# A change to a kernel

A Trainium2 kernel in raw Bass. Each change is traced through the code before it is run; then its result is given, and at the end why.

## The inputs

From the reference program:

~~~python
kernel_name = 'mk_prb_d1_jaxref_r4_a417ac'
_drawn_inputs = setup_inputs
def setup_inputs(seed: int=0):
    np.random.seed(seed)
    _w = jnp.asarray
    def _L0_attn_setup():
        import jax, jax.numpy as jnp
        import numpy as np
        D_MODEL = 256
        N_HEAD = 16
        HEAD_DIM = D_MODEL // N_HEAD
        key = jax.random.key(seed)
        k1, k2, k3 = jax.random.split(key, 3)
        x = jax.random.normal(k1, (2, 512, D_MODEL), dtype=jnp.float32)
        w_in = jax.random.normal(k2, (3 * D_MODEL, D_MODEL), dtype=jnp.float32) * (1.0 / np.sqrt(D_MODEL))
        w_out = jax.random.normal(k3, (D_MODEL, D_MODEL), dtype=jnp.float32) * (1.0 / np.sqrt(D_MODEL))
        return {'x': x, 'w_in': w_in, 'w_out': w_out}
    _L0_attn_in = _L0_attn_setup()
    def _L0_ffn_setup():
        import jax, jax.numpy as jnp
        import numpy as np
        DIM = 256
        def _reference_tuple_inner(x, W_r, W_k, W_v, mu_r, mu_k):
            B, T, C = x.shape
            x_prev = jnp.concatenate([jnp.zeros((B, 1, C), x.dtype), x[:, :-1, :]], axis=1)
            xr = mu_r * x + (1.0 - mu_r) * x_prev
            xk = mu_k * x + (1.0 - mu_k) * x_prev
            r = jax.nn.sigmoid(jnp.einsum('btc,dc->btd', xr, W_r))
            k = jnp.einsum('btc,dc->btd', xk, W_k)
            k_act = jnp.square(jax.nn.relu(k))
            out = r * jnp.einsum('btc,dc->btd', k_act, W_v)
            new_state = x[:, -1, :]
            return (out, new_state)
        key = jax.random.key(seed)
        ks = jax.random.split(key, 6)
        B, T, C = (8, 512, DIM)
        x = jax.random.normal(ks[0], (B, T, C), dtype=jnp.float32)
        s = 1.0 / np.sqrt(C)
        W_r = jax.random.uniform(ks[1], (C, C), jnp.float32, -s, s)
        W_k = jax.random.uniform(ks[2], (C, C), jnp.float32, -s, s)
        W_v = jax.random.uniform(ks[3], (C, C), jnp.float32, -s, s)
        mu_r = jax.random.uniform(ks[4], (C,), jnp.float32)
        mu_k = jax.random.uniform(ks[5], (C,), jnp.float32)
        return {'x': x, 'W_r': W_r, 'W_k': W_k, 'W_v': W_v, 'mu_r': mu_r, 'mu_k': mu_k}
    _L0_ffn_in = _L0_ffn_setup()
    _d = {'L0_attn_x': _L0_attn_in['x'], 'L0_attn_w_in': _L0_attn_in['w_in'], 'L0_attn_w_out': _L0_attn_in['w_out'], 'L0_ffn_W_r': _L0_ffn_in['W_r'], 'L0_ffn_W_k': _L0_ffn_in['W_k'], 'L0_ffn_W_v': _L0_ffn_in['W_v'], 'L0_ffn_mu_r': _L0_ffn_in['mu_r'], 'L0_ffn_mu_k': _L0_ffn_in['mu_k']}
    _x0 = _d['L0_attn_x']
    _d['L0_attn_x'] = jax.random.normal(jax.random.fold_in(jax.random.key(seed), 1), (2, 2048, 256), dtype=_x0.dtype)
    del _x0
    return _d
def setup_inputs(seed=0):
    import zlib
    import numpy as np
    out = dict(_drawn_inputs(seed))
    spreads = {}
    factors = {'L0_ffn_W_r': 3.308, 'L0_ffn_mu_r': 6.652}
    for name, (base, spread) in spreads.items():
        noise = np.random.default_rng([zlib.crc32(name.encode()), seed]).standard_normal(out[name].shape)
        drawn = base * np.exp(spread * noise) if base else spread * noise
        out[name] = jnp.asarray(drawn.astype(out[name].dtype))
    for name, factor in factors.items():
        out[name] = (out[name] * factor).astype(out[name].dtype)
    return out
~~~

## The kernel

This version passes the check below. Parts that the changes do not touch are left out, as marked.

~~~python
from contextlib import ExitStack
import concourse.bass as bass
from concourse import mybir
F32 = mybir.dt.float32
BF16 = mybir.dt.bfloat16
F32R = mybir.dt.float32r
ALU = mybir.AluOpType
ACT = mybir.ActivationFunctionType
AX_X = mybir.AxisListType.X
P = 128
B, T, C = 2, 2048, 256
H, HD = 16, 16
SCALE = 0.25
EPS = 1e-5
CC = C // P
CH = 512
NCH = T // CH
SUB = CH // P
# ... lines 19 to 57 left out
def piece(f):
# ... lines 59 to 61 left out
    return u, j, s, pc, (CH if pc < u else P * (s + 1))
# ... lines 63 to 69 left out
def weighed_columns(u, kt, part):
    q0 = first_query(u, kt)
    if kt == 0 or q0 >= CH // 2:
        return (q0, CH) if part == 1 else None
    return (q0, CH // 2) if part == 0 else (CH // 2, CH)
# ... lines 75 to 101 left out
    at, bank = uses.index((what, which)), bank_of(what, which, G)
# ... lines 103 to 109 left out
def build(nc, x, w_in_t, w_r_t, w_k_t, w_v_t, w_out_t, mu_rk, out):
    parts_d = nc.dram_tensor("parts_d", [2, 2 * B, C, T], F32, kind="Internal").ap()
    vpad_d = nc.dram_tensor("vpad_d", [B * NG, P, NT, GH * HW], F32, kind="Internal").ap()
    ffn_d = nc.dram_tensor("ffn_d", [B * T, C], F32, kind="Internal").ap()
    with ExitStack() as whole:
        ident = whole.enter_context(nc.sbuf_tensor("ident", [P, P], F32))
        w_out_sb = whole.enter_context(nc.sbuf_tensor("w_out_sb", [P, CC, C], F32))
        consts_ready = whole.enter_context(nc.semaphore("consts_ready"))
        ops = Operands(nc, whole, parts_d, vpad_d)
# ... lines 119 to 130 left out
        def sem(name):
            return ctx.enter_context(nc.semaphore(name))
# ... lines 133 to 145 left out
class Operands:
    def __init__(self, nc, ctx, parts_d, vpad_d):
        def sb(name, shape, dt=F32):
            return ctx.enter_context(nc.sbuf_tensor(name, shape, dt))
        def sem(name):
            return ctx.enter_context(nc.semaphore(name))
        self.LOADS = len(Q_PARTS) * 2 * 16
        self.q_op = sb("q_op", [P, 2, GH // 2, T], F32R)
        self.k_op = sb("k_op", [P, 2, GH // 2, T], F32R)
        self.v_sb = sb("v_sb", [P, 2, NT, GH * HW])
        self.after = sb("after", [P, 2, NT, GH, HD])
# ... lines 157 to 178 left out
        self.shift_d = nc.dram_tensor("shift_d", [2, SHIFT_PARTS, 2, GH // 2, CH], F32, kind="Internal").ap()
        self.parts_in = parts_d.rearrange("r (z b) (cc g e j d) t -> r z (b cc) g e d j t", b=B, cc=CC, g=2, e=2, j=GH // 2)
# ... lines 181 to 213 left out
    def load_scores(self, sp, i, p, half):
        cols = slice(half * (T // 2), (half + 1) * (T // 2))
        loaded = (self.front_loaded, self.back_loaded)[half][p]
        for r in range(len(Q_PARTS)):
            for e in range(2):
                rows = slice(e * HALF + r * HD, e * HALF + (r + 1) * HD)
                sp.dma_start(self.q_op[rows, p, :, cols].bitcast(F32),
# ... lines 221 to 223 left out
    def load_chunk(self, sp, c):
        cols = slice(c * CH, (c + 1) * CH)
        for r in range(len(Q_PARTS)):
            for e in range(2):
                rows = slice(e * HALF + r * HD, e * HALF + (r + 1) * HD)
                sp.dma_start(self.q_op[rows, 0, :, cols].bitcast(F32),
# ... lines 230 to 234 left out
    def place_shift(self, sp, p, u, n):
# ... lines 236 to 241 left out
        for part in range(SHIFT_PARTS):
            for e in range(2):
                row = e * HALF + ROWS + part
                sp.dma_start(self.q_op[row:row + 1, p, :, u * CH:(u + 1) * CH].bitcast(F32),
                             self.shift_d[u % 2, part, e].unsqueeze(0)).then_inc(self.shift_loaded[u % 2], 16)
# ... lines 247 to 250 left out
        values = self.v_sb[:, p].rearrange("p t (h w) -> p t h w", w=HW)
        for j in range(NT - 2, -1, -1):
            if j < NT - 2:
                pool.wait_ge(self.after_ready, n * (NT - 1) + NT - 2 - j)
            pool.tensor_tensor(self.after[:, p, j], self.after[:, p, j + 1], values[:, j + 1, :, 0:HD], ALU.add).then_inc(self.after_ready, 1)
    def score_piece(self, pe, ps_m, ring, f, p, base):
        u, j, s, pc, width = piece(f)
        pe.wait_ge(self.piece_reduced, base + f + 1 + MRING - ring)
        q0 = u * CH + s * P
        for e in (1, 0):
            rows = slice(e * HALF, e * HALF + ROWS)
            last = pe.matmul(ps_m[:, f % ring * 2 + e, 0:width], self.q_op[rows, p, j, q0:q0 + P],
                             self.k_op[rows, p, j, pc * CH:pc * CH + width], start=True, stop=(pc < u))
        if pc == u:
            for k in range(2):
                for e in (1, 0):
                    half = slice(e * HALF, (e + 1) * HALF)
                    last = pe.matmul(ps_m[:, f % ring * 2 + e, s * P + k * HALF:width], self.pick16[half, k],
                                     self.mask16[half, k, k * HALF:P], start=False, stop=(k == 1))
        last.then_inc(self.piece_ready, 1)
    def reduce_piece(self, dve, ps_m, ring, f, base):
        u, j, s, pc, width = piece(f)
        dve.wait_ge(self.piece_ready, base + f + 1)
        bank = f % ring * 2
        both = self.part_max[:, u].rearrange("p (e j s) c -> p e j s c", j=GH // 2, s=SUB)[:, :, j, s, pc]
        dve.tensor_reduce(both, ps_m[:, bank:bank + 2, 0:width], AX_X, ALU.max).then_inc(self.piece_reduced, 1)
    def max_step(self, dve, k, u, n, reduced):
        by_head = [self.shift[:, u, :, part].rearrange("p s h -> p h s") for part in range(SHIFT_PARTS)]
        if k == 0:
            dve.wait_ge(self.piece_reduced, reduced + MRING)
            dve.tensor_reduce(self.row_max[:, u].rearrange("p h s -> p (h s)"), self.part_max[:, u, :, 0:u + 2], AX_X,
                              ALU.max).then_inc(self.max_ready, 1)
        if k == 1:
            dve.wait_ge(self.max_ready, n + 1)
            dve.tensor_scalar(by_head[0].bitcast(F32R), self.row_max[:, u], -1.0, None, ALU.mult).then_inc(self.hi_ready, 1)
        if k == 2:
            dve.wait_ge(self.hi_ready, n + 1)
            dve.scalar_tensor_tensor(by_head[1], self.row_max[:, u], -1.0, by_head[0], ALU.mult,
                                     ALU.subtract).then_inc(self.shift_ready, 1)
        if k == 3:
            dve.wait_ge(self.shift_ready, n + 1)
            if n >= 2:
                dve.wait_ge(self.shift_stored, (n - 1) * (P // HW) * 16)
            dve.transpose(self.shift_t[:, u % 2], self.shift[:, u].rearrange("p s r h -> p (s r h)")).then_inc(self.shift_t_ready, 1)
    def after_piece(self, dve, f, n0, base, close):
        for u in range(NCH):
            k = f + 1 - PIECE0[u + 1]
            if k == 0 and close:
                for step in range(MAX_STEPS):
                    self.max_step(dve, step, u, n0 + u, base + PIECE0[u + 1])
            elif 0 <= k < MAX_STEPS and not (u == NCH - 1 or close):
                self.max_step(dve, k, u, n0 + u, base + PIECE0[u + 1])
def stage_tokens(nc, block, x, w_in_t, w_r_t, w_k_t, w_v_t, w_out_t, mu_rk,
                 parts_d, vpad_d, ffn_d, ident, w_out_sb, consts_ready, ops, stores):
    with ExitStack() as ctx:
        def sb(name, shape, dt=F32):
            return ctx.enter_context(nc.sbuf_tensor(name, shape, dt))
        def ps(name, shape):
            return ctx.enter_context(nc.psum_tensor(name, shape, F32))
        def sem(name):
            return ctx.enter_context(nc.semaphore(name))
        w_in_sb = sb("w_in_sb", [P, CC, 3 * C])
        w_r_sb = sb("w_r_sb", [P, CC, C])
        w_k_sb = sb("w_k_sb", [P, CC, C])
        w_v_sb = sb("w_v_sb", [P, CC, C])
        mu = sb("mu", [P, 2, CC])
        one_less_mu = sb("one_less_mu", [P, 2, CC])
        zeros = sb("zeros", [P, CC, 1])
        x_in = sb("x_in", [P, 2, SUB, C])
        stats = sb("stats", [P, SUB, 6])
        mean_var = sb("mean_var", [P, SUB, 2])
        var_eps = sb("var_eps", [P, SUB])
        root = sb("root", [P, SUB])
        inv_root = sb("inv_root", [P, SUB])
        fix = sb("fix", [P, SUB])
        rstd = sb("rstd", [P, SUB])
        xn = sb("xn", [P, SUB, C])
        xn_t = sb("xn_t", [P, CC, CH + 1])
        mixed = sb("mixed", [P, 2, CC, CH])
        parts = sb("parts", [P, 2, 2, 2 * CC, CH])
# ... lines 331 to 336 stand in the diff
        ps_m = ps("ps_pieces", [P, 2, CH])
        w_in_loaded, weights_loaded, mu_loaded = sem("w_in_loaded"), sem("weights_loaded"), sem("mu_loaded")
        x_loaded = [sem("x_loaded0"), sem("x_loaded1")]
        parts_stored, v_stored, ffn_stored, gated_ready = stores.parts_stored, stores.v_stored, stores.ffn_stored, stores.gated_ready
        setup_done, mu_ready = sem("setup_done"), sem("mu_ready")
        stats_ready, aggr_ready, var_ready = sem("stats_ready"), sem("aggr_ready"), sem("var_ready")
        root_ready, newton, rstd_ready = sem("root_ready"), sem("newton"), sem("rstd_ready")
        xn_ready, xt_ready, halo_ready, xn_t_ready = sem("xn_ready"), sem("xt_ready"), sem("halo_ready"), sem("xn_t_ready")
        prev_ready, mixed_ready = sem("prev_ready"), sem("mixed_ready")
        qk_ready, hi_ready, parts_ready = sem("qk_ready"), sem("hi_ready"), sem("parts_ready")
        v_ready, v_pad_ready = sem("v_ready"), sem("v_pad_ready")
# ... lines 348 to 353 stand in the diff
        passed = sem("passed")
        CREDIT, PARTS_STORED, FREE = stores.CREDIT, stores.PARTS, stores.FREE
        @block.sync
        def _(sp):
            def load_chunk(c):
                sp.wait_ge(parts_stored[c % 2], CREDIT + (c // 2 + 1) * PARTS_STORED)
                ops.load_chunk(sp, c)
            def batch(b, last):
                for c in range(NCH):
                    par = c % 2
                    n = b * NCH + c
                    if not (last and c == NCH - 1):
                        sp.wait_ge(ffn_ready, n * 2 + FREE)
                        sp.sem_inc(passed, 1)
                        sp.dma_start(x_in[:, 1 - par], x_tiles[n + 1]).then_inc(x_loaded[1 - par], 16)
                    if c == 1 and not last:
                        ops.place_ones(sp)
                    if c > 0 and not last:
                        load_chunk(c - 1)
                    if last and c == 0:
                        load_chunk(NCH - 1)
                        for i in range(2):
                            sp.wait_ge(v_stored[i], CREDIT + b * (NCH // 2) * SUB * 16)
                        ops.load_values(sp, 0, 0)
                    if n == B * NCH - 1:
                        ops.place_shift(sp, 0, 1, 1)
                    sp.wait_ge(v_pad_ready, (n + 1) * 2)
                    dst = vpad_d.rearrange("(b g) p t f -> b p t g f", b=B)
                    for s in range(SUB):
                        sp.dma_start(dst[b, :, c * SUB + s],
                                     v_pad[:, par, s].rearrange("p (g h) w -> p g (h w)", h=GH)).then_inc(v_stored[par], 16)
                    sp.wait_ge(parts_ready, (n + 1) * 4)
                    for part in range(2):
                        dst = parts_d[part].rearrange("(z b) (cc p) t -> b p z cc t", b=B, p=P)
                        for z in range(2):
                            sp.dma_start(dst[b, :, z, :, c * CH:(c + 1) * CH],
                                         parts[:, par, part, z * CC:(z + 1) * CC]).then_inc(parts_stored[par], 16)
                    if n == B * NCH - 2:
                        ops.place_shift(sp, 0, 0, 0)
                    sp.wait_ge(ffn_ready, n * 2 + 2 + FREE)
                    sp.dma_start(ffn_tiles[n], ffn[:, par]).then_inc(ffn_stored[par], 16)
            sp.dma_start(x_in[:, 0], x_tiles[0]).then_inc(x_loaded[0], 16)
            sp.dma_start(w_in_sb[:], w_in_t.rearrange(by_channel, p=P)).then_inc(w_in_loaded, 16)
            sp.dma_start(mu[:], mu_rk).then_inc(mu_loaded, 16)
            for w, w_sb in ((w_k_t, w_k_sb), (w_r_t, w_r_sb), (w_v_t, w_v_sb), (w_out_t, w_out_sb)):
                sp.dma_start(w_sb[:], w.rearrange(by_channel, p=P)).then_inc(weights_loaded, 16)
            for i in range(2):
                sp.sem_inc(parts_stored[i], CREDIT)
                sp.sem_inc(v_stored[i], CREDIT)
                sp.sem_inc(ffn_stored[i], CREDIT)
            sp.sem_inc(ffn_ready, FREE)
            sp.sem_inc(gate_ready, FREE)
            sp.sem_inc(gated_ready, FREE)
            sp.sem_inc(ops.piece_reduced, MRING)
            for half in range(2):
                sp.sem_inc(ops.shift_loaded[half], ops.SHIFTS)
            for b in range(B):
                batch(b, b == B - 1)
        @block.gpsimd
        def _(pool):
            def batch(b, last):
                for c in range(NCH):
                    par = c % 2
                    n = b * NCH + c
                    if last and c == NCH - 1:
                        ops.add_up_after(pool, 0, 0, 1)
                    pool.wait_ge(relu_ready, n + 1)
                    pool.tensor_tensor(k_act[:], k_act[:], k_act[:], ALU.mult).then_inc(k_act_ready, 1)
                    for half in range(2):
                        tiles = slice(half * 2, half * 2 + 2)
                        pool.wait_ge(gated_ready, FREE + n * 2 + half + 1)
                        pool.tensor_tensor(ffn[:, par, tiles], ffn[:, par, tiles], x_in[:, par, tiles],
                                           ALU.add).then_inc(ffn_ready, 1)
            pool.memset(ident[:], 0.0).then_inc(setup_done, 1)
            pool.memset(zeros[:], 0.0).then_inc(setup_done, 1)
            pool.wait_ge(setup_done, 2)
            pool.affine_select(out=ident[:], in_=ident[:], compare_op=ALU.not_equal, fill=1.0, base=0,
                               pattern=[[-1, P]], channel_multiplier=1).then_inc(consts_ready, 1)
            pool.memset(v_pad[:, :, :, :, HD:HW], 1.0).then_inc(setup_done, 1)
            ops.set_constants(pool)
            for b in range(B):
                batch(b, b == B - 1)
        def token_stats(dve, n, par, loads):
            dve.wait_ge(x_loaded[par], 16 * loads)
            for s in range(SUB):
                dve.bn_stats(stats[:, s], x_in[:, par, s]).then_inc(stats_ready, 1)
            dve.wait_ge(stats_ready, n * SUB + SUB)
            dve.sem_inc(passed, 1)
            for s in range(SUB):
                dve.bn_aggr(mean_var[:, s], stats[:, s]).then_inc(aggr_ready, 1)
            dve.wait_ge(aggr_ready, n * SUB + SUB)
            dve.tensor_scalar(var_eps[:], mean_var[:, :, 1], EPS, None, ALU.add).then_inc(var_ready, 1)
        def normalise_tokens(dve, n, par):
            dve.wait_ge(root_ready, n + 1)
            dve.reciprocal(inv_root[:], root[:]).then_inc(newton, 1)
            dve.wait_ge(newton, n * 4 + 1)
            dve.tensor_tensor(fix[:], inv_root[:], inv_root[:], ALU.mult).then_inc(newton, 1)
            dve.wait_ge(newton, n * 4 + 2)
            dve.tensor_tensor(fix[:], fix[:], var_eps[:], ALU.mult).then_inc(newton, 1)
            dve.wait_ge(newton, n * 4 + 3)
            dve.tensor_scalar(fix[:], fix[:], -0.5, 1.5, ALU.mult, ALU.add).then_inc(newton, 1)
            dve.wait_ge(newton, n * 4 + 4)
            dve.tensor_tensor(rstd[:], inv_root[:], fix[:], ALU.mult).then_inc(rstd_ready, 1)
            dve.wait_ge(rstd_ready, n + 1)
            for s in range(SUB):
                dve.tensor_scalar(xn[:, s], x_in[:, par, s], mean_var[:, s, 0:1], rstd[:, s:s + 1],
# ... lines 460 to 465 stand in the diff
                                      None, ALU.mult).then_inc(prev_ready, 1)
            def mix_tokens(n, z):
                for cc in range(CC):
                    dve.wait_ge(prev_ready, n * 4 + 2 * (1 - z) + cc + 1)
                    dve.scalar_tensor_tensor(mixed[:, z, cc], xn_t[:, cc, 1:CH + 1], mu[:, z, cc:cc + 1],
                                             mixed[:, z, cc], ALU.mult, ALU.add).then_inc(mixed_ready, 1)
            def low_part(n, par, j):
                dve.wait_ge(hi_ready, n * 4 + j + 1)
                dve.scalar_tensor_tensor(parts[:, par, 1, j], ps_qk[:, j % 2], SCALE if j < CC else 1.0,
                                         parts[:, par, 0, j], ALU.mult, ALU.subtract).then_inc(parts_ready, 1)
            def gate_half(n, par, half):
                dve.wait_ge(o_ready, n * 2 + half + 1)
                dve.wait_ge(gate_ready, FREE + n * 2 + half + 1)
                dve.tensor_tensor(ffn[:, par, half * 2:half * 2 + 2], ffn[:, par, half * 2:half * 2 + 2],
                                  ps_qk[:, half].rearrange("p (s c) -> p s c", c=C), ALU.mult).then_inc(gated_ready, 1)
            def batch(b, last):
                def pieces(c, step):
                    for f in pieces_beside_tokens(b * NCH + c, step):
                        ops.reduce_piece(dve, ps_m, 1, f, 0)
                        ops.after_piece(dve, f, 0, 0, False)
                for c in range(NCH):
                    par = c % 2
                    n = b * NCH + c
                    dve.wait_ge(xn_t_ready, n + 1)
                    prev_terms(1)
                    pieces(c, 0)
                    low_part(n, par, 0)
                    prev_terms(0)
                    pieces(c, 1)
                    low_part(n, par, 1)
                    mix_tokens(n, 1)
                    pieces(c, 2)
                    pieces(c, 3)
                    if not (last and c == NCH - 1):
                        token_stats(dve, n + 1, 1 - par, b * 2 + (c + 1) // 2 + 1)
                    low_part(n, par, 2)
                    pieces(c, 4)
                    mix_tokens(n, 0)
                    low_part(n, par, 3)
                    pieces(c, 5)
                    pieces(c, 6)
                    if not (last and c == NCH - 1):
                        normalise_tokens(dve, n + 1, 1 - par)
# ... lines 509 to 514 stand in the diff
                    gate_half(n, par, 1)
            token_stats(dve, 0, 0, 1)
            normalise_tokens(dve, 0, 0)
# ... lines 518 to 523 stand in the diff
        def _(act):
# ... lines 525 to 532 stand in the diff
            def high_part(n, par, j):
                act.wait_ge(qk_ready, n * 4 + j + 1)
                act.activation(parts[:, par, 0, j].bitcast(F32R), ps_qk[:, j % 2], ACT.Copy,
                               scale=SCALE if j < CC else 1.0).then_inc(hi_ready, 1)
            def keep_v(n, par, half):
                act.wait_ge(v_ready, n * 2 + half + 1)
                act.copy(v_pad[:, par, 2 * half:2 * half + 2, :, 0:HD],
                         ps_vr[:, half].rearrange("p s (h d) -> p s h d", d=HD)).then_inc(v_pad_ready, 1)
            def batch(b, last):
                for c in range(NCH):
                    par = c % 2
                    n = b * NCH + c
                    stores = b * 2 + c // 2
                    act.wait_ge(parts_stored[par], stores * PARTS_STORED + CREDIT)
                    high_part(n, par, 0)
                    high_part(n, par, 1)
                    act.wait_ge(v_stored[par], stores * (SUB * 16) + CREDIT)
                    keep_v(n, par, 0)
                    keep_v(n, par, 1)
                    high_part(n, par, 2)
                    high_part(n, par, 3)
                    if not (last and c == NCH - 1):
                        take_root(n + 1)
                    act.wait_ge(kt_ready, n + 1)
                    act.activation(k_act[:], ps_xt[:], ACT.Relu).then_inc(relu_ready, 1)
                    act.wait_ge(ffn_stored[par], stores * 16 + CREDIT)
                    for half in range(2):
                        act.wait_ge(r_ready, n * 2 + half + 1)
                        act.activation(ffn[:, par, half * 2:half * 2 + 2], ps_vr[:, half], ACT.Sigmoid).then_inc(gate_ready, 1)
# ... lines 562 to 567 stand in the diff
                batch(b, b == B - 1)
        @block.tensor
        def _(pe):
            def turn_tokens(n):
                pe.wait_ge(xn_ready, n * SUB + SUB)
                if not isinstance(n, int) or n > 0:
                    pe.wait_ge(relu_ready, n)
                for cc in range(CC):
                    for s in range(SUB):
                        last = pe.transpose(ps_xt[:, cc, s * P:(s + 1) * P], xn[:, s, cc * P:(cc + 1) * P], ident[:])
                last.then_inc(xt_ready, 1)
            def project_qk(n, j):
                if j >= 2:
# ... lines 581 to 589 stand in the diff
                    for cc in range(CC):
                        t = half * 2 + s
                        last = pe.matmul(psum[:, s], lhs[:, cc, t * P:(t + 1) * P], weights[:, cc],
                                         start=(cc == 0), stop=(cc == CC - 1))
                return last
            def batch(b, last_batch):
                def pieces(c, step):
                    at = (b * NCH + c, step)
                    some = pieces_beside_tokens(*at)
                    for f in some:
                        if f == 0:
                            pe.wait_ge(ops.consts_made, 10)
                        if f in PIECE0:
                            pe.wait_ge(ops.chunk_loaded[PIECE0.index(f)], 2 * ops.LOADS)
                        ops.score_piece(pe, ps_m, 1, f, 0, 0)
                for c in range(NCH):
                    n = b * NCH + c
                    pe.wait_ge(xn_t_ready, n + 1)
                    for j in range(2):
                        project_qk(n, j)
                        pieces(c, j)
                    for half in range(2):
                        pe.wait_ge(gate_ready, n * 2 + half + 1)
                        two_tiles(ps_vr[:, half], half, xn_t[:, :, 1:CH + 1], w_in_sb[:, :, 2 * C:3 * C]).then_inc(v_ready, 1)
                        pieces(c, 2 + half)
                    for j in range(2, 4):
                        project_qk(n, j)
                        pieces(c, 2 + j)
                    pe.wait_ge(weights_loaded, 16 * 4)
                    pe.wait_ge(mixed_ready, n * 4 + 2)
                    for m in range(CC):
                        for cc in range(CC):
                            last = pe.matmul(ps_xt[:, m], w_k_sb[:, cc, m * P:(m + 1) * P], mixed[:, 1, cc],
                                             start=(cc == 0), stop=(cc == CC - 1))
                        if m == CC - 1:
                            last.then_inc(kt_ready, 1)
                        pieces(c, 6 + m)
                    pe.wait_ge(mixed_ready, n * 4 + 4)
                    for half in range(2):
                        pe.wait_ge(v_pad_ready, n * 2 + half + 1)
                        two_tiles(ps_vr[:, half], half, mixed[:, 0], w_r_sb).then_inc(r_ready, 1)
                        pieces(c, 8 + half)
                    if not (last_batch and c == NCH - 1):
                        turn_tokens(n + 1)
                    pe.wait_ge(k_act_ready, n + 1)
                    for half in range(2):
                        pe.wait_ge(parts_ready, n * 4 + 3 + half)
                        two_tiles(ps_qk[:, half].rearrange("p (s c) -> p s c", c=C), half, k_act,
                                  w_v_sb).then_inc(o_ready, 1)
                        pieces(c, 10 + half)
            pe.wait_ge(consts_ready, 1)
            turn_tokens(0)
            pe.wait_ge(w_in_loaded, 16)
            for b in range(B):
                batch(b, b == B - 1)
def stage_attention(nc, block, ops, stores, ident, attn_t, ffn_d, w_out_sb, out):
    with ExitStack() as ctx:
        def sb(name, shape, dt=F32):
            return ctx.enter_context(nc.sbuf_tensor(name, shape, dt))
        def ps(name, shape):
            return ctx.enter_context(nc.psum_tensor(name, shape, F32))
        def sem(name):
            return ctx.enter_context(nc.semaphore(name))
        probs = sb("probs", [P, PRING, CH])
        masked_weight = sb("masked_weight", [P, NCH, GH * SUB])
        v_masked = sb("v_masked", [P, 2, SUB, GH * HW])
        sums = sb("sums", [P, 2, CH])
        turned = sb("turned", [P, CH])
        inv_denom = sb("inv_denom", [P, CH // HW])
        normed = sb("normed", [P, 2, CH])
        ps_s = ps("ps_s", [P, SRING, CH])
        ps_m = ps("ps_m", [P, MBANKS, CH])
        ps_o = ps("ps_o", [P, CH])
        weight_ready, diag_ready = sem("weight_ready"), sem("diag_ready")
        suffix_ready, v_after_ready = sem("suffix_ready"), sem("v_after_ready")
        scores_ready, probs_ready, probs_masked, probs_used = (
            sem("scores_ready"), sem("probs_ready"), sem("probs_masked"), sem("probs_used"))
        masked_done, sums_ready, turned_ready, denom_ready, divided, normed_ready = (
            sem("masked_done"), sem("sums_ready"), sem("turned_ready"), sem("denom_ready"),
            sem("divided"), sem("normed_ready"))
        normed_stored = [sem("normed_stored0"), sem("normed_stored1")]
        ffn_loaded = [sem(f"ffn_loaded{k}") for k in range(ORING)]
        out_stored = [sem(f"out_stored{k}") for k in range(ORING)]
        y_ready, total_ready = sem("y_ready"), sem("total_ready")
        ffn_tiles = ffn_d.rearrange("(n s p) c -> n p s c", s=SUB, p=P)
        out_tiles = out.rearrange("(n s p) c -> n p s c", s=SUB, p=P)
        passed = sem("passed_mask")
        STORES = GH * 16
        USED = PRING // GH
        q_op, k_op, v_sb, after, v_after = ops.q_op, ops.k_op, ops.v_sb, ops.after, ops.v_after
        keys_after, ones, row_max, shift_loaded, SHIFTS = ops.keys_after, ops.ones, ops.row_max, ops.shift_loaded, ops.SHIFTS
        front_loaded, back_loaded, after_ready, max_ready, shift_ready = (
            ops.front_loaded, ops.back_loaded, ops.after_ready, ops.max_ready, ops.shift_ready)
        total = [buf[:, 0, half * 8:half * 8 + 8].rearrange("p (s a) f -> p s (a f)", s=SUB)
                 for buf in (v_sb, v_after) for half in range(ORING // 2)]
        def score_bank(bank):
            return ps_s[:, bank] if bank < SRING else ps_m[:, MBANKS - WIDER + bank - SRING]
        def unit_of(i, p, u):
            return (i * 2 + p) * NCH + u
        def weighed_to(n):
            return n // NCH * KTILES + KT0[n % NCH] + USED
        @block.sync
        def _(sp):
            def keep_normed(i, p, u):
                sp.wait_ge(normed_ready, unit_of(i, p, u) + 3)
                for h in range(GH):
                    row = (p * GH + h) * HD
                    sp.dma_start(attn_t[row:row + HD, i, u * CH:(u + 1) * CH],
# ... lines 698 to 747 left out
        def _(pool):
            def weigh_after(p, u, n):
# ... lines 750 to 755 left out
                pool.tensor_tensor(v_masked[:, u % 2].rearrange("p s (h w) -> p s h w", w=HW), by_head, weight,
                                   ALU.mult).then_inc(diag_ready, 1)
# ... lines 758 to 796 left out
        def _(act):
# ... lines 798 to 810 left out
            def group(i, p, first=False, last=False):
                G = i * 2 + p
                for u in range(NCH):
                    nxt = NCH if u == NCH - 1 else 0
                    for kt in range(key_tiles(u)):
                        width = CH - first_query(u, kt)
# ... lines 817 to 841 left out
        def _(dve):
            def norm_step(k, n, par, stored):
# ... lines 844 to 853 left out
                if k == 2:
                    dve.wait_ge(denom_ready, n + 1)
                    dve.tensor_tensor(blocks[:, :, 0:HD], blocks[:, :, 0:HD],
                                      inv_denom[:].unsqueeze(2).broadcast_to([P, CH // HW, HD]), ALU.mult).then_inc(divided, 1)
# ... lines 858 to 861 left out
            def add_tile(k):
# ... lines 863 to 865 left out
                dve.tensor_tensor(total[n % ORING][:, t], total[n % ORING][:, t], ps_m[:, k % (MBANKS - WIDER), 0:C],
# ... lines 867 to 894 left out
        def _(pe):
# ... lines 896 to 916 left out
            def score_tile(u, kt, at, i, p, first, last):
# ... lines 918 to 922 left out
                pe.matmul(score_bank(bank_of("scores", slot, i * 2 + p))[:, 0:CH - q0], k_op[rows, p, h % 2, kt * P:(kt + 1) * P],
                          q_op[rows, p, h % 2, u * CH + q0:(u + 1) * CH], start=True, stop=True).then_inc(scores_ready, 1)
            def weigh_values(p, u, kt, G, part):
                n = G * NCH + u
                if weighed_columns(u, kt, part) is None:
# ... lines 928 to 935 left out
                q1, q2 = weighed_columns(u, kt, part)
                for at, h in enumerate(HEAD_AT):
# ... lines 938 to 940 left out
                if part == 1:
# ... lines 942 to 947 left out
            def finish_unit(p, u, G, step, part):
                weigh_values(p, u, key_tiles(u) - LAG + step, G, part)
            def output_tile(k):
# ... lines 951 to 957 left out
                for cc in range(CC):
                    last = pe.matmul(ps_m[:, k % (MBANKS - WIDER), 0:C], attn_t[:, b * CC + cc, c * CH + t * P:c * CH + (t + 1) * P],
                                     w_out_sb[:, cc], start=(cc == 0), stop=(cc == CC - 1))
# ... lines 961 to 973 left out
            def group(i, p, first=False, last=False):
# ... lines 975 to 978 left out
                for u in range(NCH):
                    nxt = NCH if u == NCH - 1 else 0
                    pe.wait_ge(shift_loaded[u % 2], (G * (NCH // 2) + u // 2 + 2) * SHIFTS)
                    for kt in range(key_tiles(u)):
                        at = m = 0
                        for op in order_at(u, kt, last):
# ... lines 985 to 999 left out
                            if op in "AB":
                                part = "AB".index(op)
                                if kt >= LAG:
                                    weigh_values(p, u, kt - LAG, G, part)
                                elif u > 0:
                                    finish_unit(p, u - 1, G, kt, part)
                                elif not first:
                                    finish_unit(1 - p, NCH - 1, G - 1, kt, part)
                if last:
                    masked_keys(p, NCH - 1, G)
                    for step in range(LAG):
                        for part in range(2):
                            finish_unit(p, NCH - 1, G, step, part)
# ... lines 1013 to 1024 left out
def kernel(L0_attn_x, L0_attn_w_in, L0_attn_w_out, L0_ffn_W_r, L0_ffn_W_k, L0_ffn_W_v, L0_ffn_mu_r, L0_ffn_mu_k):
# ... lines 1026 to 1031 left out
    inputs = {
        "x": laid(L0_attn_x).reshape(B * T, C),
# ... lines 1034 to 1043 left out
    y = nc.dram_tensor("y", (B * T, C), F32, kind="ExternalOutput").ap()
    build(nc, *args, y)
    r = run_bass_kernel_spmd(nc, [inputs], core_ids=[0])
    return r.results[0]["y"].reshape(B, T, C)
~~~

## The check

Each version is built for the chip and then run in the instruction-level simulator with its race detector on. The run must end, and the outputs must be finite and agree with the reference within bounds. A version can fail by a data race, a semaphore race, a deadlock, NaN or inf, wrong values, a read of memory that it has not written, or a refusal by the build. The simulator fills memory that was never written with NaN and refuses most reads of bytes that still belong to an earlier tile. The race detector takes semaphore waits and drains, with what follows from them, as order. Queue order serves between TensorE's matmuls and transposes, except in the row-tile case below; on another engine it does not order a compute instruction's write after an earlier compute instruction's read, whatever the distance. It also counts as data races, when nothing orders them, two engines on one PSUM bank and 32-partition quadrant, reads included; two matmuls from different row tiles of one tiling mode into one bank and quadrant; and two Pool instructions in which different Q7 cores both read or both write the same 16 partitions, the cores being counted from each operand's start partition. A wait on an engine's compute instruction covers its earlier compute instructions. Most reads of SBUF or PSUM bytes last written under another tensor's name are refused, padding included.

## Change 1, to the kernel above

~~~diff
--- before.py
+++ after.py
@@ -331,6 +331,8 @@
         v_pad = sb("v_pad", [P, 2, SUB, H, HW])
         k_act = sb("k_act", [P, CC, CH])
         ffn = sb("ffn", [P, 2, SUB, C])
+        split = ops.q_op[:, 1].rearrange("p j (part cc n) -> p j part cc n", part=2, cc=CC)
+        x_split, w_split = split[:, 0], split[:, 1]
         ps_xt = ps("ps_xt", [P, CC, CH])
         ps_qk = ps("ps_qk", [P, 2, CH])
         ps_vr = ps("ps_vr", [P, 2, 2, C])
@@ -348,6 +350,8 @@
         r_ready, gate_ready = sem("r_ready"), sem("gate_ready")
         kt_ready, relu_ready, k_act_ready = sem("kt_ready"), sem("relu_ready"), sem("k_act_ready")
         o_ready, ffn_ready = sem("o_ready"), sem("ffn_ready")
+        x_hi_ready, x_lo_ready = sem("x_hi_ready"), sem("x_lo_ready")
+        w_hi_ready, w_lo_ready = sem("w_hi_ready"), sem("w_lo_ready")
         x_tiles = x.rearrange("(n s p) c -> n p s c", s=SUB, p=P)
         ffn_tiles = ffn_d.rearrange("(n s p) c -> n p s c", s=SUB, p=P)
         by_channel = "(cc p) n -> p cc n"
@@ -460,6 +464,14 @@
                                   ALU.subtract, ALU.mult).then_inc(xn_ready, 1)
         @block.vector
         def _(dve):
+            def low_weights():
+                dve.wait_ge(w_hi_ready, 1)
+                dve.scalar_tensor_tensor(w_split[:, 1], w_in_sb[:, :, 0:2 * C], 1.0, w_split[:, 0].bitcast(F32),
+                                         ALU.mult, ALU.subtract).then_inc(w_lo_ready, 1)
+            def low_tokens(n):
+                dve.wait_ge(x_hi_ready, n + 1)
+                dve.scalar_tensor_tensor(x_split[:, 1], ps_xt[:], 1.0, x_split[:, 0].bitcast(F32),
+                                         ALU.mult, ALU.subtract).then_inc(x_lo_ready, 1)
             def prev_terms(z):
                 for cc in range(CC):
                     dve.tensor_scalar(mixed[:, z, cc], xn_t[:, cc, 0:CH], one_less_mu[:, z, cc:cc + 1],
@@ -509,6 +521,8 @@
                     pieces(c, 7)
                     pieces(c, 8)
                     pieces(c, 9)
+                    if not (last and c == NCH - 1):
+                        low_tokens(n + 1)
                     pieces(c, 10)
                     gate_half(n, par, 0)
                     pieces(c, 11)
@@ -518,6 +532,8 @@
             dve.wait_ge(mu_loaded, 16)
             dve.tensor_scalar(one_less_mu[:], mu[:], -1.0, 1.0, ALU.mult, ALU.add).then_inc(mu_ready, 1)
             dve.wait_ge(mu_ready, 1)
+            low_weights()
+            low_tokens(0)
             for b in range(B):
                 batch(b, b == B - 1)
         @block.scalar
@@ -525,8 +541,12 @@
             def take_root(n):
                 act.wait_ge(var_ready, n + 1)
                 act.activation(root[:], var_eps[:], ACT.Sqrt).then_inc(root_ready, 1)
+            def high_weights():
+                act.wait_ge(w_in_loaded, 16)
+                act.activation(w_split[:, 0], w_in_sb[:, :, 0:2 * C], ACT.Copy).then_inc(w_hi_ready, 1)
             def keep_tokens(n, first):
                 act.wait_ge(xt_ready, n + 1)
+                act.activation(x_split[:, 0], ps_xt[:], ACT.Copy).then_inc(x_hi_ready, 1)
                 act.copy(xn_t[:, :, 0:1], zeros[:] if first else xn_t[:, :, CH:CH + 1]).then_inc(halo_ready, 1)
                 act.wait_ge(halo_ready, n + 1)
                 act.copy(xn_t[:, :, 1:CH + 1], ps_xt[:]).then_inc(xn_t_ready, 1)
@@ -562,6 +582,7 @@
                     if not (last and c == NCH - 1):
                         keep_tokens(n + 1, c == NCH - 1)
             take_root(0)
+            high_weights()
             act.wait_ge(setup_done, 3)
             keep_tokens(0, True)
             for b in range(B):
@@ -581,9 +602,14 @@
                     pe.wait_ge(parts_ready, n * 4 + j - 1)
                 else:
                     pe.wait_ge(gated_ready, n * 2 + j + 1)
-                for cc in range(CC):
-                    last = pe.matmul(ps_qk[:, j % 2], w_in_sb[:, cc, j * P:(j + 1) * P],
-                                     xn_t[:, cc, 1:CH + 1], start=(cc == 0), stop=(cc == CC - 1))
+                products = [(w, x, cc) for w, x in ((0, 0), (1, 0), (0, 1)) for cc in range(CC)]
+                for k, (w, x, cc) in enumerate(products):
+                    if (w, j) == (1, 0):
+                        pe.wait_ge(w_lo_ready, 1)
+                    if (x, j) == (1, 0):
+                        pe.wait_ge(x_lo_ready, n + 1)
+                    last = pe.matmul(ps_qk[:, j % 2], w_split[:, w, cc, j * P:(j + 1) * P], x_split[:, x, cc],
+                                     start=(k == 0), stop=(k == len(products) - 1))
                 last.then_inc(qk_ready, 1)
             def two_tiles(psum, half, lhs, weights):
                 for s in range(2):
~~~

### Trace

1. The diff, hunk by hunk.
   - Hunk 1: `split` views `ops.q_op[:, 1]`; `x_split` is its j=0 row and `w_split` its j=1 row.
   - Hunk 2: four new semaphores, `x_hi_ready`, `x_lo_ready`, `w_hi_ready`, `w_lo_ready`.
   - Hunk 3: DVE `low_weights` (SBUF to SBUF) and `low_tokens` (reads `ps_xt`, writes `x_split[:, 1]`).
   - Hunk 4: `low_tokens(n + 1)` in the DVE batch after `pieces(c, 9)`.
   - Hunk 5: `low_weights()` and `low_tokens(0)` before the DVE batches.
   - Hunk 6: ACT `high_weights`, and a new activation from `ps_xt` at the head of `keep_tokens`.
   - Hunk 7: `high_weights()` after `take_root(0)`.
   - Hunk 8: `project_qk` makes six matmuls from the splits in place of two from `w_in_sb` and `xn_t`.

2. Shapes. `q_op` is `[P, 2, GH // 2, T]` in F32R with T = 2048. The rearrange of T into part=2, cc=2 leaves n = 512. So `x_split[:, 0]` is `[128, 2, 512]`, which matches `ps_xt` `[P, CC, CH]`. `w_split[:, 0]` is `[128, 2, 512]`, which matches `w_in_sb[:, :, 0:2 * C]`. In the matmul the stationary operand is 128x128, with `(j + 1) * P` at most 512, and the moving operand is 128x512. The output is one 2 KiB bank of `ps_qk`. No SBUF tensor is added.

3. Do other writers touch `q_op[:, 1]` during this stage? The printed `load_chunk` writes `q_op[rows, 0, ...]`, and `place_shift` is called with p=0. The bodies of `place_ones` and `set_constants` are left out, as is the junction between the two stages, so nothing is claimed of them. Both splits are written under `q_op`'s own name, by ACT and DVE, so the name on the bytes is right.

4. Operand legality. ACT reads two banks of `ps_xt`, a shape the old `act.copy(xn_t[:, :, 1:CH + 1], ps_xt[:])` also reads. `low_tokens` gives DVE one PSUM tensor input and one SBUF input; the Trainium skill's PSUM page allows a VectorE instruction at most one tensor input from PSUM, which holds. `low_weights` has two SBUF inputs, both starting at partition 0, so in the same quadrant. The matmul operands are F32R on both sides. Nothing here shows a refusal.

5. Weights on the first trip. ACT: `act.wait_ge(w_in_loaded, 16)`, then the hi activation takes `w_hi_ready` to 1. DVE: `dve.wait_ge(w_hi_ready, 1)`, then the lo write takes `w_lo_ready` to 1. PE at n=0 starts its batch after `pe.wait_ge(xn_t_ready, n + 1)`, which ACT increments after `high_weights`, so the hi part is covered. `(w, j) == (1, 0)` waits for `w_lo_ready` at 1 before the first lo weights. j = 1 to 3 follow on the same queue. Closed.

6. Tokens, the RAW side on PE. The x hi part is written earlier on ACT than the `xn_t_ready` increment, so the PE wait covers it. For lo, `pe.wait_ge(x_lo_ready, n + 1)` meets the (n+1)-th `low_tokens`: one call with 0 before the batches, then one per chunk except the last. That makes 8 for n = 0..7, and the last wait is 8. Counts agree.

7. Overwriting `x_split` for n+1. Could ACT write `x_split[:, 0]` while PE still reads chunk n? `keep_tokens(n + 1, ...)` waits `xt_ready` n+2, which `turn_tokens(n + 1)` raises on PE after all four `project_qk(n, j)`. DVE's earlier read of the hi part, in `low_tokens(n)`, comes before its `mixed_ready` increments, on which PE waits before those transposes. `low_tokens(n + 1)` waits `x_hi_ready` n+2, which follows from that same `xt_ready`. Closed.

8. Overwriting `ps_xt`. PE's W_k matmuls into `ps_xt` wait `mixed_ready` n*4+2. For n=0, `low_tokens(0)` precedes the batch and so every `mixed_ready` increment; for n+1, `low_tokens(n + 1)` sits in trip n, before trip n+1's `mix_tokens`. The wait covers the DVE read. Closed.

9. Is DVE's read of `ps_xt` kept apart from ACT's accesses? ACT in `keep_tokens(0, True)` runs `act.activation(x_split[:, 0], ps_xt[:], ACT.Copy).then_inc(x_hi_ready, 1)`, then the halo copy, then `act.wait_ge(halo_ready, n + 1)`, then `act.copy(xn_t[:, :, 1:CH + 1], ps_xt[:]).then_inc(xn_t_ready, 1)`. DVE in `low_tokens(0)` runs `dve.wait_ge(x_hi_ready, 1)`, then reads `ps_xt[:]`.
   - `x_hi_ready` reaches 1 when the first ACT read ends. That frees DVE, while ACT's second read of the same two banks is still ahead.
   - The ACT wait in between is on `halo_ready`, which ACT itself raises, so it orders nothing with DVE.
   - `low_tokens(0)` comes before the batch, hence before DVE's `dve.wait_ge(xn_t_ready, n + 1)`, so DVE does not wait for ACT's second read.
   - ACT does not wait for `x_lo_ready`; that semaphore is awaited only by PE.

   So a ScalarE read and a VectorE read of the same banks on all four quadrants have no order in either direction. The Trainium skill's PSUM page says any two of the engines on one bank and quadrant at the same time collide, reads against reads included, and that colliding readers mostly get wrong data. The check counts this pair as a data race too.

10. The middle trips and the last one that turns tokens. At n = 3, `low_tokens(4)` follows `pieces(c, 9)` and waits only `x_hi_ready` 5; ACT's second read in `keep_tokens(4, ...)` raises `xn_t_ready` to 5, which DVE awaits only at the head of the next trip. At n = 6, `low_tokens(7)` waits `x_hi_ready` 8 in the same way. The unordered pair recurs each time.

11. Remaining places. Deadlock: DVE at `low_tokens(n + 1)` needs `x_hi_ready`, from ACT after `xt_ready`, from PE's `turn_tokens(n + 1)`. That needs `xn_ready`, raised by `normalise_tokens` before it on DVE, and `relu_ready`. PE's score pieces up to step 9 need earlier DVE reductions, which precede this point, and step-10 pieces come after `turn_tokens` on PE. ACT's sigmoids need `r_ready`, raised on PE earlier. No cycle appears. Values: hi·hi + lo·hi + hi·lo drops only lo·lo, so precision looks sound.

12. Weighing. Shapes, counts and cross-engine RAW close. Step 9 does not: `low_tokens` against the second `ps_xt` read of `keep_tokens` is unordered from the first chunk on, on every schedule. The forecast is a data race reported as a PSUM bank conflict between ScalarE and VectorE on the `ps_xt` banks.

Verdict before the run: it fails with a data race (chance of passing: 4 in 100).

### Result

The version failed with a data race.

~~~text
PsumBankConflict: PSUM bank conflict (core 0): Activation READ(ps_xt) and the earlier DVE READ(ps_xt) both use PSUM bank 0, partitions 0-31, and nothing orders them: the earlier instruction is DVE instruction #21 and engine Activation is only synchronized with DVE instructions through #18.
Prior Instruction I-436 : DVE TensorScalarPtr wait:S[x_hi_ready]>=1 out=[dt.float32r@q_op_set+5120:[[8192, 128], [1, 1024]]] in=[dt.float32@ps_xt_set:[[1024, 128], [1, 1024]], 1, dt.float32@q_op_set+4096:[[8192, 128], [1, 1024]]] op0=AluOpType.mult reverse0=False op1=AluOpType.subtract reverse1=False apply_transpose=False is_tensor_scalar_addr=False is_scalar_tensor_tensor=True is_tensor_tensor_scan=False negate_second_output=False  update:S[x_lo_ready]++1
Current Instruction I-982 : ACT TensorCopy wait:S[halo_ready]>=1 out=[dt.float32@xn_t_set+1:[[1026, 128], [513, 2], [1, 512]]] in=[dt.float32@ps_xt_set:[[1024, 128], [1, 1024]]]  update:S[xn_t_ready]++1
~~~

## Trying a fix

Step 9 already found this fault: DVE's I-436 is `low_tokens(0)`, released by `x_hi_ready` at 1, and Activation's I-982 is the second read of `ps_xt`, which raises `xn_t_ready`. Waiting for `xn_t_ready` instead supplies the missing order on every trip.

~~~diff
--- before.py
+++ after.py
@@ -470,5 +470,5 @@
                                          ALU.mult, ALU.subtract).then_inc(w_lo_ready, 1)
             def low_tokens(n):
-                dve.wait_ge(x_hi_ready, n + 1)
+                dve.wait_ge(xn_t_ready, n + 1)
                 dve.scalar_tensor_tensor(x_split[:, 1], ps_xt[:], 1.0, x_split[:, 0].bitcast(F32),
                                          ALU.mult, ALU.subtract).then_inc(x_lo_ready, 1)
~~~

`xn_t_ready` at n + 1 follows both ACT reads of `ps_xt` and the hi write, so DVE's read comes after all three. ACT's second read needs nothing from `low_tokens`, so no cycle arises; PE's next write to `ps_xt` still waits on `mixed_ready`. The counts match, one per chunk. What remains is the use of `ops.q_op[:, 1]`: `place_ones`, `set_constants` and the stage junction are left out, and a fault there could have been hidden. Chance of passing: 80 in 100.

The patched version passed the check.

The run confirms that waiting for `xn_t_ready` closes the pair on every trip and that no second fault was hidden; the patched version was not run on a chip. The patch cures the fault and keeps all of the change. It gives up the overlap of `low_tokens` with ACT's halo copy, and leaves `x_hi_ready` raised but awaited nowhere. ACT could instead wait for `x_lo_ready` before its second read.

## Why change 1 failed

The deciding rule is in the check and on the Trainium skill's PSUM page: two engines on one bank and quadrant must be ordered, reads included. Before the change ACT alone read `ps_xt`, and PE's writes to it were kept apart from those reads by semaphores, so no pair of readers existed.

A chip would be harmed where the reads overlap, since that page measures an error and wrong data for colliding ScalarE and VectorE reads; this kernel on a chip is not run.

The trace in hindsight. The forecast was right, and step 9 decided it. Step 10's values hold: `low_tokens(4)` waits for 5, and `low_tokens(7)` for 8; those later pairs were not reached in the failing run. The patched version passed the whole check, which bears out step 4 on legality, steps 5 to 8 on order, and step 11 on deadlock and values. Step 3 stops at the left-out bodies of `place_ones` and `set_constants` and at the junction between the stages, and step 11's account of the pieces rests on the left-out `pieces_beside_tokens`; the passing run showed no fault there. The trace named no second fault, and none appeared.

To carry over. When a change adds a second engine as reader of a PSUM tile, check every read the first engine makes of that tile after the semaphore that releases the newcomer, because reads of one bank and quadrant by two engines also need an order.
